# A change to a kernel

A Trainium2 kernel in raw Bass. Each change is traced through the code before it is run; then its result is given, and at the end why.

## The inputs

The reference program's inputs, by name, type and shape:

~~~text
L0_attn_x: float32 [1, 2048, 128]
L0_attn_Wk: float32 [128, 128]
L0_attn_Wv: float32 [128, 128]
L0_attn_Wr: float32 [128, 128]
L0_attn_Wo: float32 [128, 128]
L0_attn_time_decay: float32 [128]
L0_attn_time_first: float32 [128]
L0_attn_mix_k: float32 [1, 1, 128]
L0_attn_mix_v: float32 [1, 1, 128]
L0_attn_mix_r: float32 [1, 1, 128]
L0_ffn_router_w: float32 [128, 8]
L0_ffn_w1: float32 [8, 128, 512]
L0_ffn_b1: float32 [8, 512]
L0_ffn_w2: float32 [8, 128, 512]
L0_ffn_b2: float32 [8, 512]
L0_ffn_w3: float32 [8, 512, 128]
L0_ffn_b3: float32 [8, 128]
~~~

## The kernel

This version passes the check below. Parts that the changes do not touch are left out, as marked.

~~~python
import concourse.bass as bass
from concourse import mybir
from contextlib import ExitStack
def rwkv_time_mix_then_routed_moe(
    nc: bass.Bass,
    x_d: bass.AP,
    wkT_d: bass.AP,
    wvT_d: bass.AP,
    wrT_d: bass.AP,
    woT_d: bass.AP,
    cols_d: bass.AP,
    router_d: bass.AP,
    wexp_d: bass.AP,
    b1_d: bass.AP,
    b2_d: bass.AP,
    b3_d: bass.AP,
    out_d: bass.AP,
):
    f32, f32r, bf16, i32 = mybir.dt.float32, mybir.dt.float32r, mybir.dt.bfloat16, mybir.dt.int32
    ALU = mybir.AluOpType
    ACT = mybir.ActivationFunctionType
    AXX = mybir.AxisListType.X
    P = 128
    T, C = x_d.shape
    E = router_d.shape[1]
    F = b1_d.shape[1]
    K = 2
    NT = T // P
    CT = 4
    CW = CT * P
    NC = T // CW
    NF = F // P
    WE = 3 * F
    PIECES = 3 * E
    RING = 6
    NS = K * T // P + E - 1
    NSP = NS + NS % 2
    KN = K * NT
    EPS = 1e-5
    NEG = -1e38
    NB3 = E * C // P
    ROUND_UP = 0.496
    TO_INTEGER = 1.5 * 2 ** 23
    QUARTERS = 4
    xn2_d = nc.dram_tensor("xn2_rows", (T, C), f32, kind="Internal").ap()
    z_d = nc.dram_tensor("expert_rows", (K * T, C), f32, kind="Internal").ap()
    bias_d = nc.dram_tensor("bias_rows", (3, 2, E * F), f32, kind="Internal").ap()
    with ExitStack() as ctx:
        def sb(name, shape, dt=f32):
            return ctx.enter_context(nc.sbuf_tensor(name, shape, dt))
        def sem(name):
            return ctx.enter_context(nc.semaphore(name))
# ... lines 53 to 64 left out
        wdec = sb("wdec", [C, 1])
        wdec_row = sb("wdec_row", [C, CW])
# ... lines 67 to 89 left out
        sca_now = sb("sca_now", [P, 2], i32)
        psum = [ctx.enter_context(nc.psum_tensor(f"bank{i}", [P, 512], f32)) for i in range(8)]
        ident_ready, consts_ready = sem("ident_ready"), sem("consts_ready")
        pool_step = sem("pool_step")
        cols_in, proj_in, router_in, bias_in = sem("cols_in"), sem("proj_in"), sem("router_in"), sem("bias_in")
        x_in = [sem(f"x_in{c}") for c in range(NC)]
        wdec_exp, mix_ready, wscaled = sem("wdec_exp"), sem("mix_ready"), sem("wscaled")
        w_in = [sem(f"w_in{i}") for i in range(RING)]
        whi_ready, wlo_ready = sem("whi_ready"), sem("wlo_ready")
        bhi_ready, blo_ready, bias_out, bias_back, bias_pad = (
            sem("bhi_ready"), sem("blo_ready"), sem("bias_out"), sem("bias_back"), sem("bias_pad"))
        stats_ready, aggr_ready, lnv_ready, rstd0_ready, newton, rstd_ready = (
            sem("stats_ready"), sem("aggr_ready"), sem("lnv_ready"),
            sem("rstd0_ready"), sem("newton"), sem("rstd_ready"))
        nmr_ready, qsum_ready = sem("nmr_ready"), sem("qsum_ready")
        xn_ready, xnT_psum, xnT_ready, xnT_pad = sem("xn_ready"), sem("xnT_psum"), sem("xnT_ready"), sem("xnT_pad")
        k_psum, v_psum, r_psum = sem("k_psum"), sem("v_psum"), sem("r_psum")
        k_ready, v_ready, absr, er_ready, softplus_ready, logsig_ready = (
            sem("k_ready"), sem("v_ready"), sem("absr"), sem("er_ready"), sem("softplus_ready"), sem("logsig_ready"))
        state_pad, m_ready, a_ready, b_ready, d_ready, dmin_ready, dmax_ready = (
            sem("state_pad"), sem("m_ready"), sem("a_ready"), sem("b_ready"), sem("d_ready"),
            sem("dmin_ready"), sem("dmax_ready"))
# ... lines 112 to 134 left out
        def sp(name, shape, dt=f32):
            return phase.enter_context(nc.sbuf_tensor(name, shape, dt))
# ... lines 137 to 194 left out
        ps_R = psum[6:8]
        pe_rows, pe_y = psum[0], psum[7]
        pe_h1, pe_h2, pe_hT = psum[1:3], psum[3:5], psum[5:7]
        def tiles(buf, c):
            return buf[:, c * CT:(c + 1) * CT]
        def ln_tiles(g):
            if g < 2:
                return slice(CT, NT) if g else slice(0, CT)
            return slice(NT + (g - 2) * CT, NT + (g - 1) * CT)
        def ln_count(g):
            return ln_tiles(g).stop
        def raw_piece(k):
            raw = w_raw[:, k % RING]
            return raw if k % 3 < 2 else raw.rearrange("p (b c) -> p b c", c=C)
        def split_piece(k):
            part = w_two[:, k * 2 * F:(k + 1) * 2 * F]
            if k % 3 < 2:
                return part[:, 0:F], part[:, F:]
            part = part.rearrange("p (b h c) -> p h b c", h=2, c=C)
            return part[:, 0], part[:, 1]
        @block.sync
        def _(sp):
            def load_weights(k):
                if k >= RING:
                    sp.wait_ge(wlo_ready, k - RING + 1)
                sp.dma_start(w_raw[:, k % RING], wexp_d[:, k // 3, k % 3 * F:(k % 3 + 1) * F])\
                  .then_inc(w_in[k % RING], 16)
            def load_tokens(c):
                sp.dma_start(tiles(xs, c), x_d.rearrange("(n p) c -> p n c", p=P)[:, c * CT:(c + 1) * CT])\
                  .then_inc(x_in[c], 16)
            load_tokens(0)
            sp.dma_start(cols[:], cols_d).then_inc(cols_in, 16)
# ... lines 227 to 260 left out
            for c in range(NC):
                sp.wait_ge(out_ready, c + 1)
                sp.dma_start(out_d.rearrange("(n p) c -> p n c", p=P)[:, c * CT:(c + 1) * CT], tiles(xs, c))\
                  .then_inc(out_stored, 16)
            sp.wait_ge(out_stored, 16 * NC)
        @block.gpsimd
        def _(pool):
# ... lines 268 to 307 left out
            g.tensor_tensor(b_lo[:], b_raw[:], b_hi[:].bitcast(f32), ALU.subtract).then_inc(blo_ready, 1)
            def weights_lo(k):
                pool.wait_ge(whi_ready, k + 1)
                hi, lo = split_piece(k)
                g.tensor_tensor(lo, raw_piece(k), hi.bitcast(f32), ALU.subtract).then_inc(wlo_ready, 1)
            def key_exponent(c):
                b = c % 2
                pool.wait_ge(m_ready, c + 1)
                if c >= 2:
                    pool.wait_ge(den_ready, c - 1)
                g.tensor_tensor(eb[:, b], kk[:, b], mst[:, 1 + c * CW:1 + (c + 1) * CW], ALU.subtract)\
                 .then_inc(b_ready, 1)
            def decay_exponent(c):
                pool.wait_ge(m_ready, c + 1)
                if c >= 2:
                    pool.wait_ge(den_ready, c - 1)
                    pool.wait_ge(num_ready, c - 1)
                g.tensor_tensor(ea[:, c % 2], mst[:, c * CW:(c + 1) * CW], mst[:, 1 + c * CW:1 + (c + 1) * CW],
                                ALU.subtract).then_inc(a_ready, 1)
            def state_value(c):
                b = c % 2
                pool.wait_ge(eb_ready, c + 1)
                pool.wait_ge(v_ready, c + 1)
                pool.wait_ge(d_ready, c + 1)
                g.tensor_tensor(kk[:, b], eb[:, b], vv[:, b], ALU.mult).then_inc(pv_ready, 1)
            def current_share(c):
                b = c % 2
                pool.wait_ge(e2_ready, c + 1)
                g.tensor_tensor(vv[:, b], e2[:, b], vv[:, b], ALU.mult).then_inc(n2_ready, 1)
            def add_shares(c):
                b = c % 2
                pool.wait_ge(n1_ready, c + 1)
                pool.wait_ge(n2_ready, c + 1)
                g.tensor_tensor(e1[:, b], e1[:, b], vv[:, b], ALU.add).then_inc(n_ready, 1)
            weights_lo(0)
            weights_lo(1)
            weights_lo(2)
            key_exponent(0)
            decay_exponent(0)
            state_value(0)
            decay_exponent(1)
            key_exponent(1)
            current_share(0)
            add_shares(0)
            state_value(1)
            current_share(1)
            decay_exponent(2)
            add_shares(1)
            key_exponent(2)
            state_value(2)
            decay_exponent(3)
            key_exponent(3)
            current_share(2)
            state_value(3)
            add_shares(2)
            current_share(3)
            weights_lo(3)
            weights_lo(4)
            weights_lo(5)
            add_shares(3)
            for k in range(6, PIECES):
                weights_lo(k)
            for h in range(2):
                part = slice(h * KN // 2, (h + 1) * KN // 2)
                pool.wait_ge(hi_oh_ready, h + 1)
                g.tensor_tensor(hi_kn[:, part], hi_oh[:, part],
                                kn_id[:, part].unsqueeze(2).broadcast_to([P, KN // 2, NSP]), ALU.mult)\
                 .then_inc(hi_kn_ready, 1)
            def gather(j, p, waits=True):
                if waits:
                    pool.wait_ge(rowsT_psum, j - 1)
                    pool.sem_inc(pool_passed, 1)
                g.tensor_copy(gat_now[:, p:p + 1], gat_i[:, bass.ds(j, 1)]).then_inc(gat_ready, 1)
                pool.wait_ge(gat_ready, j + 1)
                pool.sem_inc(pool_passed, 1)
                g.indirect_dma_start(
                    out=rows[:, p], out_offset=None, in_=xn2_d,
                    in_offset=bass.IndirectOffsetOnAxis(ap=gat_now[:, p:p + 1], axis=0))\
                 .then_inc(rows_in[p], 16)
            def scatter(j, p):
                pool.wait_ge(y_ready, j + 1)
                pool.sem_inc(pool_passed, 1)
                g.tensor_copy(sca_now[:, p:p + 1], sca_i[:, bass.ds(j, 1)]).then_inc(sca_ready, 1)
                pool.wait_ge(sca_ready, j + 1)
                pool.sem_inc(pool_passed, 1)
                g.indirect_dma_start(
                    out=z_d, out_offset=bass.IndirectOffsetOnAxis(ap=sca_now[:, p:p + 1], axis=0),
                    in_=yrow[:, p], in_offset=None, bounds_check=K * T - 1, oob_is_err=False)\
                 .then_inc(y_out[p], 16)
# ... lines 397 to 399 left out
            LAG = 5
# ... lines 401 to 410 left out
        def _(act):
            a = nc.scalar
            act.preload_act_table_set("natural_log_exp_and_others")
            act.wait_ge(cols_in, 16)
            a.activation(wdec[:], cols[:, 0:1], ACT.Exp).then_inc(wdec_exp, 1)
            def inverse_root_guess(g):
                s, n = ln_tiles(g), g + 1
                act.wait_ge(aggr_ready, ln_count(g))
                act.wait_ge(ident_ready, 1)
                a.activation(lnv[:, s], mv[:, s, 1], ACT.Ln, bias=eps[:, 0:1]).then_inc(lnv_ready, 1)
                act.wait_ge(lnv_ready, n)
                a.activation(rstd0[:, s], lnv[:, s], ACT.Exp, scale=-0.5).then_inc(rstd0_ready, 1)
            def token_rows(c):
                act.wait_ge(nmr_ready, 1 + (c > 0))
                for t in range(c * CT, (c + 1) * CT):
                    a.activation(xn[:, c, t % CT], xs[:, t], ACT.Identity, bias=nmr[:, t:t + 1],
                                 scale=rstd[:, t:t + 1]).then_inc(xn_ready, 1)
            def token_columns(c):
                act.wait_ge(xnT_psum, c + 1)
                a.activation(xnT[:, 1 + c * CW:1 + (c + 1) * CW], ps_T[:], ACT.Copy).then_inc(xnT_ready, 1)
            def keys(c):
                act.wait_ge(k_psum, c + 1)
                if c >= 2:
                    act.wait_ge(num_ready, c - 1)
                a.activation(kk[:, c % 2], ps_K[:], ACT.Copy).then_inc(k_ready, 1)
            def values(c):
                act.wait_ge(v_psum, c + 1)
                if c >= 2:
                    act.wait_ge(n_ready, c - 1)
                a.activation(vv[:, c % 2], ps_V[:], ACT.Copy).then_inc(v_ready, 1)
            def receptance_magnitude(c):
                act.wait_ge(r_psum, c + 1)
                if c >= 2:
                    act.wait_ge(scale_log, c - 1)
                a.activation(rr[:, c % 2], ps_R[c % 2][:], ACT.Abs).then_inc(absr, 1)
            def receptance_exponential(c):
                act.wait_ge(absr, c + 1)
                a.activation(rr[:, c % 2], rr[:, c % 2], ACT.Exp, scale=-1.0).then_inc(er_ready, 1)
            def receptance_logarithm(c):
                act.wait_ge(er_ready, c + 1)
                a.activation(rr[:, c % 2], rr[:, c % 2], ACT.Ln, bias=1.0).then_inc(softplus_ready, 1)
            def weights_hi(k):
                act.wait_ge(w_in[k % RING], 16 * (k // RING + 1))
                a.activation(split_piece(k)[0], raw_piece(k), ACT.Copy).then_inc(whi_ready, 1)
            def decay_exponential(c):
                act.wait_ge(a_ready, c + 1)
                act.wait_ge(mix_ready, 2)
                a.activation(ea[:, c % 2], ea[:, c % 2], ACT.Exp, bias=wdec[:, 0:1]).then_inc(ea_ready, 1)
            def key_exponential(c):
                act.wait_ge(b_ready, c + 1)
                a.activation(eb[:, c % 2], eb[:, c % 2], ACT.Exp).then_inc(eb_ready, 1)
            def past_exponential(c):
                act.wait_ge(dmax_ready, c + 1)
                a.activation(e1[:, c % 2], e1[:, c % 2], ACT.Exp, scale=-1.0).then_inc(e1_ready, 1)
            def current_exponential(c):
                act.wait_ge(dmin_ready, c + 1)
                a.activation(e2[:, c % 2], e2[:, c % 2], ACT.Exp).then_inc(e2_ready, 1)
            def denominator_logarithm(c):
                act.wait_ge(qsum_ready, c + 1)
                a.activation(qq[:, c % 2], qq[:, c % 2], ACT.Ln).then_inc(lnq_ready, 1)
            def output_scale(c):
                act.wait_ge(scale_log, c + 1)
                a.activation(qq[:, c % 2], qq[:, c % 2], ACT.Exp).then_inc(scale_ready, 1)
            def second_rows(c):
                act.wait_ge(nmr_ready, 3 + c)
                for t in range(c * CT, (c + 1) * CT):
                    a.activation(xn[:, c, t % CT], xs[:, t], ACT.Identity, bias=nmr[:, NT + t:NT + t + 1],
                                 scale=rstd[:, NT + t:NT + t + 1]).then_inc(xn2_ready[c], 1)
            def second_columns(c):
                act.wait_ge(xn2T_psum, c + 1)
                if c >= 2:
                    act.wait_ge(logits_psum, c - 1)
                a.activation(xn2T[:, c % 2], ps_T2[c % 2][:], ACT.Copy).then_inc(xn2T_ready, 1)
                act.wait_ge(xn2_ready[c], CT)
                act.dma_start(xn2_d.rearrange("(n p) c -> p n c", p=P)[:, c * CT:(c + 1) * CT], xn[:, c])\
                   .then_inc(xn2_out[c], 16)
            inverse_root_guess(0)
            token_rows(0)
            token_columns(0)
            inverse_root_guess(1)
            weights_hi(0)
            weights_hi(1)
            act.wait_ge(bias_in, 48)
            act.wait_ge(bias_pad, 1)
            a.activation(b_hi[:], b_raw[:], ACT.Copy).then_inc(bhi_ready, 1)
            token_rows(1)
            keys(0)
            token_rows(2)
            weights_hi(2)
            token_columns(1)
            values(0)
            key_exponential(0)
            receptance_magnitude(0)
            decay_exponential(0)
            keys(1)
            past_exponential(0)
            current_exponential(0)
            receptance_exponential(0)
            token_rows(3)
            receptance_logarithm(0)
            decay_exponential(1)
            token_columns(2)
            denominator_logarithm(0)
            key_exponential(1)
            values(1)
            receptance_magnitude(1)
            past_exponential(1)
            receptance_exponential(1)
            output_scale(0)
            receptance_logarithm(1)
            current_exponential(1)
            keys(2)
            token_columns(3)
            denominator_logarithm(1)
            values(2)
            decay_exponential(2)
            output_scale(1)
            keys(3)
            receptance_magnitude(2)
            key_exponential(2)
            current_exponential(2)
            past_exponential(2)
            receptance_exponential(2)
            receptance_logarithm(2)
            values(3)
            weights_hi(3)
            decay_exponential(3)
            denominator_logarithm(2)
            key_exponential(3)
            receptance_magnitude(3)
            receptance_exponential(3)
            past_exponential(3)
            current_exponential(3)
            output_scale(2)
            receptance_logarithm(3)
            weights_hi(4)
            weights_hi(5)
            denominator_logarithm(3)
            weights_hi(6)
            weights_hi(7)
            weights_hi(8)
            inverse_root_guess(2)
            output_scale(3)
            second_rows(0)
            weights_hi(9)
            inverse_root_guess(3)
            weights_hi(10)
            weights_hi(11)
            second_columns(0)
            second_rows(1)
            inverse_root_guess(4)
            weights_hi(12)
            weights_hi(13)
            second_columns(1)
            inverse_root_guess(5)
            weights_hi(14)
            weights_hi(15)
            second_columns(2)
            weights_hi(16)
            second_columns(3)
            weights_hi(17)
            weights_hi(18)
            weights_hi(19)
            weights_hi(20)
            weights_hi(21)
            weights_hi(22)
            act.wait_ge(gate_log, 2)
            a.activation(pr[:], pr[:], ACT.Exp).then_inc(exp_ready, 1)
# ... lines 579 to 584 left out
            def x_hi(j, p, first=False):
                act.wait_ge(rowsT_psum, j + 1)
                if not first:
                    act.wait_ge(h2_psum, j - 1)
                a.activation(xh[:, p], pe_rows[:, 0:P], ACT.Copy).then_inc(xh_ready, 1)
            def silu_of(j, p, first=False):
                act.wait_ge(h1_psum, j + 1)
                if not first:
                    act.wait_ge(hid_ready, j - 1)
                a.activation(silu[:, p], pe_h1[p][:], ACT.Silu).then_inc(silu_ready, 1)
            def hid_hi(j, p, first=False):
                act.wait_ge(hidT_psum, j + 1)
                if not first:
                    act.wait_ge(y_psum, j - 1)
                a.activation(hh[:, p], pe_hT[p][:], ACT.Copy).then_inc(hh_ready, 1)
# ... lines 600 to 626 left out
        def _(dve):
            v = nc.vector
            def statistics(g):
                s, n = ln_tiles(g), ln_count(g)
                for t in range(s.start, s.stop):
                    v.bn_stats(stats[:, t], xs[:, t % NT]).then_inc(stats_ready, 1)
            def aggregate(g):
                s, n = ln_tiles(g), ln_count(g)
                dve.wait_ge(stats_ready, n)
                for t in range(s.start, s.stop):
                    v.bn_aggr(mv[:, t], stats[:, t]).then_inc(aggr_ready, 1)
            def newton_step(g):
                s, n = ln_tiles(g), g + 1
                dve.wait_ge(rstd0_ready, n)
                v.scalar_tensor_tensor(nwt[:, s], rstd0[:, s], -0.5, rstd0[:, s], ALU.mult, ALU.mult)\
                 .then_inc(newton, 1)
                dve.wait_ge(newton, 2 * n - 1)
                v.scalar_tensor_tensor(nwt[:, s], mv[:, s, 1], EPS, nwt[:, s], ALU.add, ALU.mult).then_inc(newton, 1)
                dve.wait_ge(newton, 2 * n)
                v.scalar_tensor_tensor(rstd[:, s], nwt[:, s], 1.5, rstd0[:, s], ALU.add, ALU.mult)\
                 .then_inc(rstd_ready, 1)
                dve.wait_ge(rstd_ready, n)
                v.scalar_tensor_tensor(nmr[:, s], mv[:, s, 0], -1.0, rstd[:, s], ALU.mult, ALU.mult)\
                 .then_inc(nmr_ready, 1)
            def prepare_decay():
                dve.wait_ge(wdec_exp, 1)
                v.tensor_scalar(wdec[:], wdec[:], -1.0, None, ALU.mult).then_inc(mix_ready, 1)
                v.memset(wdec_row[:], 0.0).then_inc(mix_ready, 1)
                dve.wait_ge(mix_ready, 2)
                v.tensor_scalar(wdec_row[:], wdec_row[:], wdec[:, 0:1], None, ALU.add).then_inc(mix_ready, 1)
            def prepare_projections():
                v.tensor_scalar(omix[:], cols[:, 2:5], -1.0, 1.0, ALU.mult, ALU.add).then_inc(mix_ready, 1)
                dve.wait_ge(mix_ready, 4)
                dve.wait_ge(proj_in, 64)
                for i in range(3):
                    v.tensor_scalar(wcur[:, i], wT[:, i], cols[:, 2 + i:3 + i], None, ALU.mult).then_inc(wscaled, 1)
                    v.tensor_scalar(wprev[:, i], wT[:, i], omix[:, i:i + 1], None, ALU.mult).then_inc(wscaled, 1)
            def span(c):
                return slice(1 + c * CW, 1 + (c + 1) * CW), slice(c * CW, (c + 1) * CW)
            def running_maximum(c):
                now, prev = span(c)
                dve.wait_ge(k_ready, c + 1)
                v.tensor_tensor_scan(mst[:, now], wdec_row[:], kk[:, c % 2], mst[:, c * CW:c * CW + 1],
                                     ALU.add, ALU.max).then_inc(m_ready, 1)
            def output_exponent(c):
                now, prev = span(c)
                dve.wait_ge(m_ready, c + 1)
                if c >= 2:
                    dve.wait_ge(o_psum, c - 1)
                v.scalar_tensor_tensor(e1[:, c % 2], kk[:, c % 2], cols[:, 1:2], mst[:, prev], ALU.add, ALU.subtract)\
                 .then_inc(d_ready, 1)
            def d_min(c):
                dve.wait_ge(d_ready, c + 1)
                if c >= 2:
                    dve.wait_ge(n2_ready, c - 1)
                v.tensor_scalar(e2[:, c % 2], e1[:, c % 2], 0.0, None, ALU.min).then_inc(dmin_ready, 1)
            def d_max(c):
                v.tensor_scalar(e1[:, c % 2], e1[:, c % 2], 0.0, None, ALU.max).then_inc(dmax_ready, 1)
            def denominator(c):
                now, prev = span(c)
                dve.wait_ge(ea_ready, c + 1)
                dve.wait_ge(eb_ready, c + 1)
                v.tensor_tensor_scan(den[:, now], ea[:, c % 2], eb[:, c % 2], den[:, c * CW:c * CW + 1],
                                     ALU.mult, ALU.add).then_inc(den_ready, 1)
            def numerator(c):
                now, prev = span(c)
                dve.wait_ge(pv_ready, c + 1)
                v.tensor_tensor_scan(num[:, now], ea[:, c % 2], kk[:, c % 2], num[:, c * CW:c * CW + 1],
                                     ALU.mult, ALU.add).then_inc(num_ready, 1)
            def past_denominator(c):
                now, prev = span(c)
                dve.wait_ge(e1_ready, c + 1)
                dve.wait_ge(den_ready, c + 1)
                v.tensor_tensor(qq[:, c % 2], e1[:, c % 2], den[:, prev], ALU.mult).then_inc(q1_ready, 1)
            def output_denominator(c):
                dve.wait_ge(q1_ready, c + 1)
                dve.wait_ge(e2_ready, c + 1)
                v.tensor_tensor(qq[:, c % 2], e2[:, c % 2], qq[:, c % 2], ALU.add).then_inc(qsum_ready, 1)
            def past_numerator(c):
                now, prev = span(c)
                dve.wait_ge(num_ready, c + 1)
                v.tensor_tensor(e1[:, c % 2], e1[:, c % 2], num[:, prev], ALU.mult).then_inc(n1_ready, 1)
            def log_sigmoid(c):
                dve.wait_ge(softplus_ready, c + 1)
                v.scalar_tensor_tensor(rr[:, c % 2], ps_R[c % 2][:], 0.0, rr[:, c % 2], ALU.min, ALU.subtract)\
                 .then_inc(logsig_ready, 1)
            def output_scale_log(c):
                dve.wait_ge(lnq_ready, c + 1)
                dve.wait_ge(logsig_ready, c + 1)
                v.tensor_tensor(qq[:, c % 2], rr[:, c % 2], qq[:, c % 2], ALU.subtract).then_inc(scale_log, 1)
            def output(c):
                dve.wait_ge(scale_ready, c + 1)
                dve.wait_ge(n_ready, c + 1)
                v.tensor_tensor(e1[:, c % 2], e1[:, c % 2], qq[:, c % 2], ALU.mult).then_inc(rwkv_ready, 1)
            def residual(c):
                dve.wait_ge(o_psum, c + 1)
                v.tensor_tensor(tiles(xs, c), ps_O[:].rearrange("p (t c) -> p t c", c=C), tiles(xs, c),
                                ALU.add).then_inc(x2_ready, 1)
            def second_statistics(c):
                dve.wait_ge(x2_ready, c + 1)
                statistics(2 + c)
            def second_rows(c):
                dve.wait_ge(nmr_ready, 3 + c)
                dve.wait_ge(xnT_psum, NC)
                for t in range(c * CT, (c + 1) * CT):
                    v.tensor_scalar(xn[:, c, t % CT], xs[:, t], rstd[:, NT + t:NT + t + 1],
                                    nmr[:, NT + t:NT + t + 1], ALU.mult, ALU.add).then_inc(xn2_ready[c], 1)
            dve.wait_ge(x_in[0], 16)
            statistics(0)
            aggregate(0)
            newton_step(0)
            dve.wait_ge(cols_in, 16)
            prepare_decay()
            prepare_projections()
            for c in range(1, NC):
                dve.wait_ge(x_in[c], 16)
            statistics(1)
            aggregate(1)
            newton_step(1)
            v.memset(b_raw[:, 2, NB3:], 0.0).then_inc(bias_pad, 1)
            dve.wait_ge(state_pad, 3)
            running_maximum(0)
            output_exponent(0)
            d_min(0)
            d_max(0)
            denominator(0)
            running_maximum(1)
            past_denominator(0)
            numerator(0)
            output_exponent(1)
            output_denominator(0)
            d_min(1)
            log_sigmoid(0)
            past_numerator(0)
            d_max(1)
            output_scale_log(0)
            denominator(1)
            past_denominator(1)
            numerator(1)
            output(0)
            output_denominator(1)
            running_maximum(2)
            log_sigmoid(1)
            past_numerator(1)
            output_scale_log(1)
            output_exponent(2)
            output(1)
            d_min(2)
            residual(0)
            d_max(2)
            running_maximum(3)
            denominator(2)
            past_denominator(2)
            output_exponent(3)
            output_denominator(2)
            d_min(3)
            numerator(2)
            log_sigmoid(2)
            past_numerator(2)
            d_max(3)
            denominator(3)
            output_scale_log(2)
            past_denominator(3)
            second_statistics(0)
            output(2)
            numerator(3)
            residual(1)
            output_denominator(3)
            past_numerator(3)
            aggregate(2)
            log_sigmoid(3)
            output_scale_log(3)
            newton_step(2)
            second_statistics(1)
            residual(2)
            aggregate(3)
            output(3)
            newton_step(3)
            second_statistics(2)
            aggregate(4)
            residual(3)
            second_statistics(3)
            newton_step(4)
            aggregate(5)
            second_rows(2)
            newton_step(5)
            second_rows(3)
            n = [0]
            def step(ins):
                n[0] += 1
                ins.then_inc(route, 1)
                dve.wait_ge(route, n[0])
            def over_e(t):
                return t.unsqueeze(2).broadcast_to([P, NT, E])
# ... lines 821 to 824 left out
            step(v.tensor_scalar(desc[:], iota_f[:, 0:E], -1.0, float(E), ALU.mult, ALU.add))
            dve.wait_ge(logits_psum, NC)
            for k in range(K):
                score = logits if k == 0 else rest[:]
# ... lines 829 to 856 left out
            for h in range(2):
# ... lines 858 to 861 left out
                if h == 0:
                    v.scalar_tensor_tensor(lo_f[:], hi_f[:], -float(P), slot[:], ALU.mult, ALU.add).then_inc(route, 1)
                    n[0] += 1
            dve.wait_ge(route, n[0])
# ... lines 866 to 875 left out
            step(v.tensor_scalar(id_i[:], ps_L[:, 256:256 + NSP], -1.0, None, ALU.add))
            v.tensor_scalar(gat_i[:], id_i[:], T - 1, None, ALU.bitwise_and).then_inc(idx_ready, 1)
            v.tensor_scalar(sca_i[:], id_i[:], 4 * K * T - 1, None, ALU.bitwise_and).then_inc(idx_ready, 1)
            dve.wait_ge(exp_ready, 1)
            step(v.tensor_reduce(total[:], pr[:, :, 0:E], AXX, ALU.add))
            step(v.reciprocal(gates[:, 0], total[:]))
            v.tensor_tensor(gates[:, 1], pr[:, :, E], gates[:, 0], ALU.mult).then_inc(gates_ready, 1)
            def x_lo(j, p):
                dve.wait_ge(xh_ready, j + 1)
                v.tensor_tensor(xl[:, p], pe_rows[:, 0:P], xh[:, p].bitcast(f32), ALU.subtract)\
                 .then_inc(xl_ready, 1)
            def hidden(j, p, first=False):
                dve.wait_ge(silu_ready, j + 1)
                dve.wait_ge(h2_psum, j + 1)
                if not first:
                    dve.wait_ge(hidT_psum, j - 1)
                v.tensor_tensor(hid[:, p], silu[:, p], pe_h2[p][:], ALU.mult).then_inc(hid_ready, 1)
            def hid_lo(j, p):
                dve.wait_ge(hh_ready, j + 1)
                v.tensor_tensor(hl[:, p], pe_hT[p][:], hh[:, p].bitcast(f32), ALU.subtract).then_inc(hl_ready, 1)
            def y_copy(j, p, scattered=None):
                dve.wait_ge(y_psum, j + 1)
                if scattered is not None:
                    dve.wait_ge(y_out[p], scattered)
                v.tensor_reduce(yrow[:, p], pe_y[:, 0:2 * C].rearrange("p (h c) -> p c h", h=2), AXX, ALU.add)\
                 .then_inc(y_ready, 1)
# ... lines 902 to 930 left out
            for c in range(NC):
                dve.wait_ge(z_in[0][c], 16)
                for t in range(c * CT, (c + 1) * CT):
                    v.scalar_tensor_tensor(xs[:, t], zrow[:, 0, t], gates[:, 0, t:t + 1], xs[:, t],
                                           ALU.mult, ALU.add).then_inc(mixed, 1)
                dve.wait_ge(mixed, CT * (c + 1))
                dve.wait_ge(z2_scaled, CT * (c + 1))
                v.tensor_tensor(tiles(xs, c), tiles(xs, c), tiles(zrow[:, 1], c), ALU.add).then_inc(out_ready, 1)
        @block.tensor
        def _(pe):
            m = nc.tensor
            pe.wait_ge(ident_ready, 1)
            def keep_clock(n, bank):
                for _ in range(n):
                    m.matmul(bank[:], ones_bf[:], spare[:], start=True, stop=True)
            keep_clock(12, ps_O)
            def rows_to_channels(c):
                if c:
                    pe.wait_ge(xnT_ready, c)
                for t in range(CT):
                    pe.wait_ge(xn_ready, c * CT + t + 1)
                    last = m.transpose(ps_T[:, t * P:(t + 1) * P], xn[:, c, t], ident[:])
                last.then_inc(xnT_psum, 1)
            def project(c, w):
                bank, done, free, n = ((ps_K, k_psum, k_ready, c), (ps_V, v_psum, v_ready, c),
                                       (ps_R[c % 2], r_psum, logsig_ready, c - 1))[w]
                pe.wait_ge(xnT_ready, c + 1)
                if n >= 1:
                    pe.wait_ge(free, n)
                m.matmul(bank[:], wcur[:, w], xnT[:, 1 + c * CW:1 + (c + 1) * CW], start=True, stop=False)
                m.matmul(bank[:], wprev[:, w], xnT[:, c * CW:(c + 1) * CW], start=False, stop=True).then_inc(done, 1)
            KEYS, VALUES, RECEPTANCES = range(3)
            def project_output(c):
                pe.wait_ge(rwkv_ready, c + 1)
                if c:
                    pe.wait_ge(x2_ready, c)
                for t in range(CT):
                    last = m.matmul(ps_O[:, t * C:(t + 1) * C], e1[:, c % 2, t * P:(t + 1) * P], wT[:, 3],
                                    start=True, stop=True)
                last.then_inc(o_psum, 1)
            def second_to_channels(c):
                if c >= 2:
                    pe.wait_ge(xn2T_ready, c - 1)
                for t in range(CT):
                    pe.wait_ge(xn2_ready[c], t + 1)
                    last = m.transpose(ps_T2[c % 2][:, t * P:(t + 1) * P], xn[:, c, t], ident[:])
                last.then_inc(xn2T_psum, 1)
            def router_logits(c):
                pe.wait_ge(xn2T_ready, c + 1)
                for t in range(CT):
                    n = (c * CT + t) * E
                    last = m.matmul(ps_L[:, n:n + E], xn2T[:, c % 2, t * P:(t + 1) * P], router[:], start=True, stop=True)
                last.then_inc(logits_psum, 1)
            rows_to_channels(0)
            pe.wait_ge(wscaled, 6)
            pe.wait_ge(xnT_pad, 1)
            project(0, KEYS)
            project(0, VALUES)
            rows_to_channels(1)
            project(0, RECEPTANCES)
            project(1, KEYS)
            project(1, VALUES)
            rows_to_channels(2)
            project(1, RECEPTANCES)
            project(2, KEYS)
            rows_to_channels(3)
            project(2, VALUES)
            project_output(0)
            project(3, KEYS)
            project(2, RECEPTANCES)
            project(3, VALUES)
            project_output(1)
            project(3, RECEPTANCES)
            keep_clock(22, ps_L)
            project_output(2)
            pe.wait_ge(router_in, 16)
            second_to_channels(0)
            project_output(3)
            router_logits(0)
            second_to_channels(1)
            router_logits(1)
            second_to_channels(2)
            second_to_channels(3)
            router_logits(2)
            router_logits(3)
            pe.wait_ge(mask_ready, 1)
            m.matmul(ps_K[:, 0:E * NT], ones_bf[:], mask[:].rearrange("p e n -> p (e n)"), start=True, stop=True)
            m.matmul(ps_rank[:, 0:E * NT], not_before[:], mask[:].rearrange("p e n -> p (e n)"), start=True, stop=True)\
             .then_inc(rank_psum, 1)
            for kn in range(KN):
# ... lines 1021 to 1029 left out
            def expert_of(j):
                _, (e,) = nc.values_load_multi_w_load_instructions(
                    te_i[0:1, bass.ds(j, 1)], engines=[mybir.EngineType.PE], min_val=0, max_val=E - 1,
                    skip_runtime_bounds_check_because="it is a count over E - 1 comparisons")
                return e
            def rows_T(j, p, landed, first=False):
                pe.wait_ge(rows_in[p], landed)
                if not first:
                    pe.wait_ge(xl_ready, j)
                m.transpose(pe_rows[:, 0:P], rows[:, p], ident[:]).then_inc(rowsT_psum, 1)
            def up(j, p, first=False):
                e = expert_of(j)
                pe.wait_ge(xl_ready, j + 1)
                for h, (bank, done, free) in enumerate(((pe_h1, h1_psum, silu_ready), (pe_h2, h2_psum, hid_ready))):
                    if not first:
                        pe.wait_ge(free, j - 1)
                    hi, lo = (w_two[:, bass.ds(e * (2 * WE) + (2 * h + i) * F, F)] for i in range(2))
                    m.matmul(bank[p][:], xh[:, p], hi, start=True, stop=False)
                    m.matmul(bank[p][:], sel[h][:], bias[:, bass.ds(e * F, F)], start=False, stop=False)
                    m.matmul(bank[p][:], xh[:, p], lo, start=False, stop=False)
                    m.matmul(bank[p][:], xl[:, p], hi, start=False, stop=True)\
                     .then_inc(done, 1)
            def hid_T(j, p, first=False):
                pe.wait_ge(hid_ready, j + 1)
                if not first:
                    pe.wait_ge(hl_ready, j - 1)
                for f in range(NF):
                    last = m.transpose(pe_hT[p][:, f * P:(f + 1) * P], hid[:, p, f * P:(f + 1) * P], ident[:])
                last.then_inc(hidT_psum, 1)
            def down(j, p, first=False):
                e = expert_of(j)
                pe.wait_ge(hl_ready, j + 1)
                if not first:
                    pe.wait_ge(y_ready, j)
                for f in range(NF):
                    part = slice(f * P, (f + 1) * P)
                    at = e * (2 * WE) + (4 * F + 2 * f * C)
                    m.matmul(pe_y[:, 0:2 * C], hh[:, p, part], w_two[:, bass.ds(at, 2 * C)], start=f == 0, stop=False)
                    m.matmul(pe_y[:, 0:C], hl[:, p, part], w_two[:, bass.ds(at, C)], start=False, stop=False)
                last = m.matmul(pe_y[:, 0:C], sel[2][:], bias[:, bass.ds(e * C, C)], start=False, stop=True)
                last.then_inc(y_psum, 1)
            pe.wait_ge(offs_ready, 1)
            pe.wait_ge(whi_ready, PIECES)
            pe.wait_ge(wlo_ready, PIECES)
            pe.wait_ge(bias_back, 16)
            rows_T(0, 0, 16, first=True)
# ... lines 1076 to 1100 left out
def kernel(**inputs):
# ... lines 1102 to 1105 left out
    B, T, C = a["L0_attn_x"].shape
    E, H, F = a["L0_ffn_w1"].shape
    P = 128
# ... lines 1109 to 1125 left out
    for name, v in laid.items():
        v = np.ascontiguousarray(v)
        arrays[f"in_{name}"] = v
        args.append(nc.dram_tensor(f"in_{name}", v.shape, mybir.dt.from_np(v.dtype), kind="ExternalInput").ap())
    args.append(nc.dram_tensor("out_0", (T, C), mybir.dt.float32, kind="ExternalOutput").ap())
# ... lines 1131 to 1134 left out
~~~

## The check

Each version is built for the chip and then run in the instruction-level simulator with its race detector on. The run must end, and the outputs must be finite and agree with the reference within bounds. A version can fail by a data race, a semaphore race, a deadlock, NaN or inf, wrong values, a read of memory that it has not written, or a refusal by the build. The simulator fills memory that was never written with NaN and refuses most reads of bytes that still belong to an earlier tile.

## Change 1, to the kernel above

~~~diff
--- before.py
+++ after.py
@@ -93,7 +93,7 @@
         pool_step = sem("pool_step")
         cols_in, proj_in, router_in, bias_in = sem("cols_in"), sem("proj_in"), sem("router_in"), sem("bias_in")
         x_in = [sem(f"x_in{c}") for c in range(NC)]
-        wdec_exp, mix_ready, wscaled = sem("wdec_exp"), sem("mix_ready"), sem("wscaled")
+        wdec_exp, decay_ready, mix_ready, wscaled = sem("wdec_exp"), sem("decay_ready"), sem("mix_ready"), sem("wscaled")
         w_in = [sem(f"w_in{i}") for i in range(RING)]
         whi_ready, wlo_ready = sem("whi_ready"), sem("wlo_ready")
         bhi_ready, blo_ready, bias_out, bias_back, bias_pad = (
@@ -198,9 +198,9 @@
         def tiles(buf, c):
             return buf[:, c * CT:(c + 1) * CT]
         def ln_tiles(g):
-            if g < 2:
-                return slice(CT, NT) if g else slice(0, CT)
-            return slice(NT + (g - 2) * CT, NT + (g - 1) * CT)
+            if g < 3:
+                return (slice(0, CT), slice(CT, 2 * CT), slice(2 * CT, NT))[g]
+            return slice(NT + (g - 3) * CT, NT + (g - 2) * CT)
         def ln_count(g):
             return ln_tiles(g).stop
         def raw_piece(k):
@@ -341,18 +341,18 @@
                 g.tensor_tensor(e1[:, b], e1[:, b], vv[:, b], ALU.add).then_inc(n_ready, 1)
             weights_lo(0)
             weights_lo(1)
+            decay_exponent(0)
+            key_exponent(0)
             weights_lo(2)
-            key_exponent(0)
-            decay_exponent(0)
-            state_value(0)
             decay_exponent(1)
             key_exponent(1)
+            state_value(0)
+            state_value(1)
             current_share(0)
             add_shares(0)
-            state_value(1)
             current_share(1)
+            add_shares(1)
             decay_exponent(2)
-            add_shares(1)
             key_exponent(2)
             state_value(2)
             decay_exponent(3)
@@ -363,9 +363,8 @@
             current_share(3)
             weights_lo(3)
             weights_lo(4)
-            weights_lo(5)
             add_shares(3)
-            for k in range(6, PIECES):
+            for k in range(5, PIECES):
                 weights_lo(k)
             for h in range(2):
                 part = slice(h * KN // 2, (h + 1) * KN // 2)
@@ -421,7 +420,7 @@
                 act.wait_ge(lnv_ready, n)
                 a.activation(rstd0[:, s], lnv[:, s], ACT.Exp, scale=-0.5).then_inc(rstd0_ready, 1)
             def token_rows(c):
-                act.wait_ge(nmr_ready, 1 + (c > 0))
+                act.wait_ge(nmr_ready, min(c, 2) + 1)
                 for t in range(c * CT, (c + 1) * CT):
                     a.activation(xn[:, c, t % CT], xs[:, t], ACT.Identity, bias=nmr[:, t:t + 1],
                                  scale=rstd[:, t:t + 1]).then_inc(xn_ready, 1)
@@ -454,7 +453,7 @@
                 a.activation(split_piece(k)[0], raw_piece(k), ACT.Copy).then_inc(whi_ready, 1)
             def decay_exponential(c):
                 act.wait_ge(a_ready, c + 1)
-                act.wait_ge(mix_ready, 2)
+                act.wait_ge(decay_ready, 2)
                 a.activation(ea[:, c % 2], ea[:, c % 2], ACT.Exp, bias=wdec[:, 0:1]).then_inc(ea_ready, 1)
             def key_exponential(c):
                 act.wait_ge(b_ready, c + 1)
@@ -472,7 +471,7 @@
                 act.wait_ge(scale_log, c + 1)
                 a.activation(qq[:, c % 2], qq[:, c % 2], ACT.Exp).then_inc(scale_ready, 1)
             def second_rows(c):
-                act.wait_ge(nmr_ready, 3 + c)
+                act.wait_ge(nmr_ready, 4 + c)
                 for t in range(c * CT, (c + 1) * CT):
                     a.activation(xn[:, c, t % CT], xs[:, t], ACT.Identity, bias=nmr[:, NT + t:NT + t + 1],
                                  scale=rstd[:, NT + t:NT + t + 1]).then_inc(xn2_ready[c], 1)
@@ -486,88 +485,89 @@
                    .then_inc(xn2_out[c], 16)
             inverse_root_guess(0)
             token_rows(0)
+            inverse_root_guess(1)
             token_columns(0)
-            inverse_root_guess(1)
             weights_hi(0)
             weights_hi(1)
+            keys(0)
+            token_rows(1)
+            inverse_root_guess(2)
+            token_columns(1)
+            values(0)
             act.wait_ge(bias_in, 48)
             act.wait_ge(bias_pad, 1)
             a.activation(b_hi[:], b_raw[:], ACT.Copy).then_inc(bhi_ready, 1)
-            token_rows(1)
-            keys(0)
+            weights_hi(2)
             token_rows(2)
-            weights_hi(2)
-            token_columns(1)
-            values(0)
+            keys(1)
+            decay_exponential(0)
             key_exponential(0)
+            past_exponential(0)
             receptance_magnitude(0)
-            decay_exponential(0)
-            keys(1)
-            past_exponential(0)
             current_exponential(0)
             receptance_exponential(0)
+            values(1)
+            key_exponential(1)
+            token_columns(2)
             token_rows(3)
+            decay_exponential(1)
             receptance_logarithm(0)
-            decay_exponential(1)
-            token_columns(2)
+            past_exponential(1)
+            receptance_magnitude(1)
             denominator_logarithm(0)
-            key_exponential(1)
-            values(1)
-            receptance_magnitude(1)
-            past_exponential(1)
+            current_exponential(1)
             receptance_exponential(1)
+            token_columns(3)
+            receptance_logarithm(1)
+            keys(2)
             output_scale(0)
-            receptance_logarithm(1)
-            current_exponential(1)
-            keys(2)
-            token_columns(3)
             denominator_logarithm(1)
             values(2)
+            receptance_magnitude(2)
+            keys(3)
             decay_exponential(2)
             output_scale(1)
-            keys(3)
-            receptance_magnitude(2)
             key_exponential(2)
+            receptance_exponential(2)
+            values(3)
+            receptance_logarithm(2)
+            past_exponential(2)
             current_exponential(2)
-            past_exponential(2)
-            receptance_exponential(2)
-            receptance_logarithm(2)
-            values(3)
+            decay_exponential(3)
+            receptance_magnitude(3)
+            key_exponential(3)
+            current_exponential(3)
+            past_exponential(3)
+            denominator_logarithm(2)
+            receptance_exponential(3)
+            receptance_logarithm(3)
             weights_hi(3)
-            decay_exponential(3)
-            denominator_logarithm(2)
-            key_exponential(3)
-            receptance_magnitude(3)
-            receptance_exponential(3)
-            past_exponential(3)
-            current_exponential(3)
-            output_scale(2)
-            receptance_logarithm(3)
             weights_hi(4)
             weights_hi(5)
+            inverse_root_guess(3)
+            output_scale(2)
             denominator_logarithm(3)
             weights_hi(6)
+            second_rows(0)
             weights_hi(7)
+            output_scale(3)
             weights_hi(8)
-            inverse_root_guess(2)
-            output_scale(3)
-            second_rows(0)
+            inverse_root_guess(4)
+            second_columns(0)
+            second_rows(1)
             weights_hi(9)
-            inverse_root_guess(3)
+            inverse_root_guess(5)
+            second_columns(1)
             weights_hi(10)
             weights_hi(11)
-            second_columns(0)
-            second_rows(1)
-            inverse_root_guess(4)
+            inverse_root_guess(6)
             weights_hi(12)
+            second_columns(2)
             weights_hi(13)
-            second_columns(1)
-            inverse_root_guess(5)
             weights_hi(14)
+            second_columns(3)
             weights_hi(15)
-            second_columns(2)
             weights_hi(16)
-            second_columns(3)
             weights_hi(17)
             weights_hi(18)
             weights_hi(19)
@@ -650,13 +650,13 @@
                  .then_inc(nmr_ready, 1)
             def prepare_decay():
                 dve.wait_ge(wdec_exp, 1)
-                v.tensor_scalar(wdec[:], wdec[:], -1.0, None, ALU.mult).then_inc(mix_ready, 1)
-                v.memset(wdec_row[:], 0.0).then_inc(mix_ready, 1)
-                dve.wait_ge(mix_ready, 2)
-                v.tensor_scalar(wdec_row[:], wdec_row[:], wdec[:, 0:1], None, ALU.add).then_inc(mix_ready, 1)
+                v.tensor_scalar(wdec[:], wdec[:], -1.0, None, ALU.mult).then_inc(decay_ready, 1)
+                v.memset(wdec_row[:], 0.0).then_inc(decay_ready, 1)
+                dve.wait_ge(decay_ready, 2)
+                v.tensor_scalar(wdec_row[:], wdec_row[:], wdec[:, 0:1], None, ALU.add).then_inc(decay_ready, 1)
             def prepare_projections():
                 v.tensor_scalar(omix[:], cols[:, 2:5], -1.0, 1.0, ALU.mult, ALU.add).then_inc(mix_ready, 1)
-                dve.wait_ge(mix_ready, 4)
+                dve.wait_ge(mix_ready, 1)
                 dve.wait_ge(proj_in, 64)
                 for i in range(3):
                     v.tensor_scalar(wcur[:, i], wT[:, i], cols[:, 2 + i:3 + i], None, ALU.mult).then_inc(wscaled, 1)
@@ -724,9 +724,9 @@
                                 ALU.add).then_inc(x2_ready, 1)
             def second_statistics(c):
                 dve.wait_ge(x2_ready, c + 1)
-                statistics(2 + c)
+                statistics(3 + c)
             def second_rows(c):
-                dve.wait_ge(nmr_ready, 3 + c)
+                dve.wait_ge(nmr_ready, 4 + c)
                 dve.wait_ge(xnT_psum, NC)
                 for t in range(c * CT, (c + 1) * CT):
                     v.tensor_scalar(xn[:, c, t % CT], xs[:, t], rstd[:, NT + t:NT + t + 1],
@@ -734,82 +734,86 @@
             dve.wait_ge(x_in[0], 16)
             statistics(0)
             aggregate(0)
+            dve.wait_ge(x_in[1], 16)
+            statistics(1)
             newton_step(0)
+            aggregate(1)
             dve.wait_ge(cols_in, 16)
-            prepare_decay()
             prepare_projections()
-            for c in range(1, NC):
+            for c in range(2, NC):
                 dve.wait_ge(x_in[c], 16)
-            statistics(1)
-            aggregate(1)
+            statistics(2)
             newton_step(1)
             v.memset(b_raw[:, 2, NB3:], 0.0).then_inc(bias_pad, 1)
             dve.wait_ge(state_pad, 3)
+            prepare_decay()
             running_maximum(0)
+            aggregate(2)
             output_exponent(0)
+            newton_step(2)
             d_min(0)
             d_max(0)
+            running_maximum(1)
             denominator(0)
-            running_maximum(1)
             past_denominator(0)
+            output_exponent(1)
+            d_min(1)
+            output_denominator(0)
+            d_max(1)
             numerator(0)
-            output_exponent(1)
-            output_denominator(0)
-            d_min(1)
+            past_numerator(0)
+            denominator(1)
             log_sigmoid(0)
-            past_numerator(0)
-            d_max(1)
+            numerator(1)
             output_scale_log(0)
-            denominator(1)
             past_denominator(1)
-            numerator(1)
+            output_denominator(1)
+            past_numerator(1)
+            running_maximum(2)
             output(0)
-            output_denominator(1)
-            running_maximum(2)
             log_sigmoid(1)
-            past_numerator(1)
             output_scale_log(1)
+            residual(0)
             output_exponent(2)
             output(1)
+            running_maximum(3)
             d_min(2)
-            residual(0)
             d_max(2)
-            running_maximum(3)
             denominator(2)
+            output_exponent(3)
             past_denominator(2)
-            output_exponent(3)
-            output_denominator(2)
             d_min(3)
             numerator(2)
+            d_max(3)
+            output_denominator(2)
+            denominator(3)
+            past_numerator(2)
             log_sigmoid(2)
-            past_numerator(2)
-            d_max(3)
-            denominator(3)
+            second_statistics(0)
+            past_denominator(3)
+            aggregate(3)
             output_scale_log(2)
-            past_denominator(3)
-            second_statistics(0)
+            residual(1)
+            numerator(3)
+            output_denominator(3)
+            newton_step(3)
+            past_numerator(3)
+            log_sigmoid(3)
             output(2)
-            numerator(3)
-            residual(1)
-            output_denominator(3)
-            past_numerator(3)
-            aggregate(2)
-            log_sigmoid(3)
+            second_statistics(1)
             output_scale_log(3)
-            newton_step(2)
-            second_statistics(1)
+            aggregate(4)
             residual(2)
-            aggregate(3)
             output(3)
-            newton_step(3)
+            newton_step(4)
             second_statistics(2)
-            aggregate(4)
             residual(3)
+            aggregate(5)
             second_statistics(3)
-            newton_step(4)
-            aggregate(5)
+            newton_step(5)
             second_rows(2)
-            newton_step(5)
+            aggregate(6)
+            newton_step(6)
             second_rows(3)
             n = [0]
             def step(ins):
@@ -990,14 +994,14 @@
             project(0, RECEPTANCES)
             project(1, KEYS)
             project(1, VALUES)
+            project(1, RECEPTANCES)
             rows_to_channels(2)
-            project(1, RECEPTANCES)
             project(2, KEYS)
             rows_to_channels(3)
             project(2, VALUES)
+            project(2, RECEPTANCES)
+            project(3, KEYS)
             project_output(0)
-            project(3, KEYS)
-            project(2, RECEPTANCES)
             project(3, VALUES)
             project_output(1)
             project(3, RECEPTANCES)
@@ -1010,8 +1014,8 @@
             second_to_channels(1)
             router_logits(1)
             second_to_channels(2)
+            router_logits(2)
             second_to_channels(3)
-            router_logits(2)
             router_logits(3)
             pe.wait_ge(mask_ready, 1)
             m.matmul(ps_K[:, 0:E * NT], ones_bf[:], mask[:].rearrange("p e n -> p (e n)"), start=True, stop=True)
~~~

### Trace

1. Hunks in order, no judgement yet.
- Semaphores: `decay_ready` is added beside `mix_ready`.
- `ln_tiles`: groups are now 0:4, 4:8, 8:NT, then four second-layer groups. This touches `stats`, `mv`, `rstd`, `nmr`.
- Pool: decay/key/state/share calls are reordered, and `weights_lo(5)` moves after `add_shares(3)`.
- ACT: waits on `nmr_ready` and `decay_ready` change, and the call list is reordered.
- `prepare_decay` counts on `decay_ready`; `prepare_projections` waits `mix_ready` 1.
- DVE: group indices shift by one, `prepare_decay()` moves to just before `running_maximum(0)`, and the call list is reordered.
- PE: projections, `project_output(0)` and `router_logits(2)` move.

2. Semaphore split. `decay_ready` receives three increments: the negation of `wdec`, the memset of `wdec_row`, and the final add into `wdec_row`. Its printed waits are `dve.wait_ge(decay_ready, 2)` and `act.wait_ge(decay_ready, 2)`. The third increment comes from an instruction behind DVE's own wait for 2, so only the first two can satisfy either wait. ACT reads `wdec` only after its negation. No ambiguous wait appears. `mix_ready` now has one increment and one wait for 1, covering `omix` before `wprev` uses it.

3. Layer-norm groups, taking NT = CT*NC = 16. `ln_count` gives 4, 8, 16, 20, 24, 28, 32. `aggregate(2)` waits `stats_ready` 16 and `statistics(2)` supplies tiles 8 to 15. `newton_step(g)` uses n = g+1 and the steps run in order 0 to 6. `token_rows(0..3)` wait 1, 2, 3, 3. Second-layer row c waits 4+c, and `newton_step(3+c)` makes that value. Counts agree through the last trip, `aggregate(6)` with 32.

4. Start-up cycle question: does ACT's `inverse_root_guess(2)` wait on something behind it? It needs `aggr_ready` 16 from `aggregate(2)`, which follows `running_maximum(0)`, which waits `k_ready` 1. `keys(0)` is earlier on ACT than that guess, and PE's `project(0, KEYS)` needs `wscaled` 6, issued before `prepare_decay()`. `token_rows(1)` needs `newton_step(1)`, also before `running_maximum(0)`. The start drains.

5. `prepare_decay()` in its new place. DVE now issues, back to back:
`v.tensor_scalar(wdec_row[:], wdec_row[:], wdec[:, 0:1], None, ALU.add).then_inc(decay_ready, 1)`
and then, in `running_maximum(0)`,
`dve.wait_ge(k_ready, c + 1)` and `v.tensor_tensor_scan(mst[:, now], wdec_row[:], kk[:, c % 2], ...)`.
The scan reads all of `wdec_row`, which the instruction in front of it wrote. What orders the write's completion before that read?

6. Before the change, the answer was `dve.wait_ge(mix_ready, 4)` in `prepare_projections`. Increments 1 and 2 were already collected by the inner wait, so 4 required both the final add and `omix`. The scan came after it. Now that wait is `mix_ready` 1 and runs before `prepare_decay()`. It says nothing about `decay_ready` 3.

7. Could `k_ready` 1 order it indirectly? Its chain is ACT `keys(0)`, then `k_psum` from PE, then `wscaled` 6, `xnT_ready` 1 and `xnT_pad`. The DVE part ends at `prepare_projections`, before `prepare_decay`. No link includes the final add. `state_pad` 3 is waited before `prepare_decay()`. ACT's `decay_exponential(0)` waits only 2 and comes after Pool's `a_ready`, which itself needs `m_ready` from this scan. So no wait on any engine covers the third increment before the read.

8. Does being on one in-order engine close it? The Trainium skill, on VectorE, states that the DRAIN does not make a same-engine read-after-write safe: with no semaphore a following op can read stale data, above all at the tail. One intervening DVE op removes the staleness, but there is no intervening engine op here; the wait is a sequencer instruction. The rest of this kernel takes such waits, for example `decay_ready` 2 before the add reads the memset, and `q1_ready` before `qq` is read again. Thus an SBUF write and read of `wdec_row` remain unordered.

9. Other read-after-write pairs in the DVE order. `running_maximum(1)` reads the last column of `mst` from trip 0, but `output_exponent(0)` has waited `m_ready` 1. Trips 2 and 3 follow `output_exponent(1)` and `(2)`. `denominator(1)` follows `past_denominator(0)`, with `den_ready` 1; `denominator(3)` follows `past_denominator(2)`. `numerator(1)` follows `past_numerator(0)`, with `num_ready` 1. The last, `numerator(3)`, follows `past_numerator(2)`. These hold.

10. Buffer reuse. `key_exponent(2)` waits `den_ready` 1 before rewriting `eb[0]`, and Pool's earlier `state_value(0)` finished reading it before its `pv_ready`, which `numerator(0)` and `num_ready` 1 follow; `decay_exponent(2)` waits that. `keys(2)` waits `num_ready` 1 before overwriting `kk[0]`. `values(2)` waits `n_ready` 1. `output_exponent(2)` waits `o_psum` 1 before rewriting `e1[0]`.

11. Middle and final deadlock check. `keys(3)` needs `num_ready` 2; `numerator(1)` sits before `running_maximum(3)` on DVE. `state_value(1)` on Pool needs eb, v and d counts of 2, all reached without Pool's `add_shares(0)`. `decay_exponential(2)` needs Pool past `add_shares(1)`, which needs `past_numerator(1)`, earlier than `output(0)`. PE's `project_output(0)` needs `output(0)`, which depends on `output_scale(0)` and `add_shares(0)`; of PE's work, `keys(3)` needs only the earlier `project(3, KEYS)`. `weights_hi(11)` needs `wlo_ready` 6, and `weights_lo(5)` follows `add_shares(3)`, fed by `past_numerator(3)` before that ACT point. `router_logits(2)` needs `xn2T_ready` 3; `second_columns(2)` needs the transpose already issued and `logits_psum` 1. No cycle is found. The aliases in the omitted declarations cannot be checked.

12. Forecast: the moved `wdec_row` add is followed directly by the scan that reads it, while the removed `mix_ready` 4 wait has no counterpart for `decay_ready` 3. The missing edge exists on every schedule and occurs early in the run. The counts, operands and queue order show no earlier failure, so a data race on `wdec_row` is expected to be reported first.

Verdict before the run: it fails with a data race (chance of passing: 5 in 100).

### Result

The version failed with a data race.

~~~text
RaceCondition: Single-core race (core 0)
READ(wdec_row) without proper synchronization with prior op WRITE(wdec_row) which is DVE instruction #43, but this READ is only synchronized with DVE instructions through #42.
Prior Instruction I-864 : DVE TensorScalarPtr wait:S[decay_ready]>=2 out=[dt.float32@wdec_row_set:[[512, 128], [1, 512]]] in=[dt.float32@wdec_row_set:[[512, 128], [1, 512]], dt.float32@wdec_set:[[1, 128], [1, 1]]] op0=AluOpType.add reverse0=False op1=AluOpType.bypass reverse1=False apply_transpose=False is_tensor_scalar_addr=False is_scalar_tensor_tensor=False is_tensor_tensor_scan=False negate_second_output=False  update:S[decay_ready]++1
Current Instruction I-866 : DVE TensorScalarPtr wait:S[k_ready]>=1 out=[dt.float32@mst_set+1:[[2049, 128], [1, 512]]] in=[dt.float32@wdec_row_set:[[512, 128], [1, 512]], dt.float32@mst_set:[[2049, 128], [1, 1]], dt.float32@kk_set:[[1024, 128], [1, 512]]] op0=AluOpType.add reverse0=False op1=AluOpType.max reverse1=False apply_transpose=False is_tensor_scalar_addr=False is_scalar_tensor_tensor=True is_tensor_tensor_scan=True negate_second_output=False  update:S[m_ready]++1
~~~

## Trying a fix

Steps 5 to 8 found this fault: instruction #43, I-864, is the third `decay_ready` increment, and I-866 reads `wdec_row` knowing DVE only through #42. The repair can supply a wait for 3 behind that add, before any scan.

~~~diff
--- before.py
+++ after.py
@@ -655,4 +655,5 @@
                 dve.wait_ge(decay_ready, 2)
                 v.tensor_scalar(wdec_row[:], wdec_row[:], wdec[:, 0:1], None, ALU.add).then_inc(decay_ready, 1)
+                dve.wait_ge(decay_ready, 3)
             def prepare_projections():
                 v.tensor_scalar(omix[:], cols[:, 2:5], -1.0, 1.0, ALU.mult, ALU.add).then_inc(mix_ready, 1)
~~~

The count of 3 is reached only when the final add completes, so every later scan is ordered after it. No deadlock can come from the wait, since all three increments are issued earlier on DVE. The ACT wait for 2 stays safe: the third increment follows DVE's own wait for 2. The remaining risk is a second fault in the reordered lists or in left-out bank aliases, which the early race hid. Chance of passing: 87 in 100.

The patched version passed the check.

The run confirms that the one added wait closes the race on `wdec_row` and that the reordered lists and left-out aliases hid no second fault in the simulator; the patched version was not run on a chip. The patch cures the fault. It gives up no part of the change. The same wait inside `running_maximum`, before the scan, would also serve.

## Why change 1 failed

The deciding rule is in the message, and the Trainium skill's VectorE page agrees: same-engine order and the DRAIN do not make a read-after-write safe. Before the change, `dve.wait_ge(mix_ready, 4)` stood between the add and every scan. The page's measured cases are a `[P,1]` scalar and a read of the tail just written. This scan streams 512 columns from the start, so whether a chip would read stale values here is unclear.

The trace in hindsight. Steps 5 to 8 decided the case, and their conclusion holds. One clause of step 8, "above all at the tail", is not what the page says: its `[P,1]` scalar was stale in every element, and the tail is its second case. The row pitch 2049 of `mst` in the message fits T = 2048, and so the NT = 16 that step 3 took, with counts 4, 8, 16 up to 32; the declaration of `mst` is left out. The patched version keeps the new orders and passes, which settles in the simulator the cycle and reuse doubts of steps 9 to 11. Step 7 used `state_pad`, whose increments are left out, but its wait stands before `prepare_decay()` and cannot cover the add. Step 11 left the omitted declarations open, and said so.

To carry over. When a shared semaphore is split and its producer block is moved, take each removed threshold, list every write that it covered, and find for each the wait, direct or through a chain of semaphores, that still orders it before the first reader, same-engine readers included.
